# A change to a kernel

A Trainium2 kernel in raw Bass. Each change is traced through the code before it is run; then its result is given, and at the end why.

## The inputs

From the reference program:

~~~python
kernel_name = 'mk_adaln_ffn_d2_seqx_r8_c73b8c'
~~~

The reference program's inputs, by name, type and shape:

~~~text
x: float32 [8, 128, 256]
cond_1: float32 [8, 1]
itok_Bx257_0_4111: int32 [8, 257]
itok_B_37_3939: int32 [8]
L0_cond_Wq: float32 [256, 256]
L0_cond_Wk: float32 [256, 256]
L0_cond_Wv: float32 [256, 256]
L0_cond_Wo: float32 [256, 256]
L0_ffn_norm1_w: float32 [256]
L0_ffn_norm2_w: float32 [256]
L0_ffn_wq: float32 [256, 2048]
L0_ffn_wk: float32 [256, 512]
L0_ffn_wv: float32 [256, 512]
L0_ffn_wo: float32 [2048, 256]
L0_ffn_gate_w: float32 [256, 8]
L0_ffn_w1: float32 [8, 256, 512]
L0_ffn_w3: float32 [8, 256, 512]
L0_ffn_w2: float32 [8, 512, 256]
L1_cond_Wq: float32 [256, 256]
L1_cond_Wk: float32 [128, 256]
L1_cond_Wv: float32 [128, 256]
L1_cond_Wo: float32 [256, 256]
L1_cond_q_norm_scale: float32 [32]
L1_cond_k_norm_scale: float32 [32]
L1_cond_k_blocks: float32 [4112, 4, 16, 32]
L1_cond_v_blocks: float32 [4112, 4, 16, 32]
L1_ffn_gate_w: float32 [256, 8]
L1_ffn_w1: float32 [8, 256, 128]
L1_ffn_b1: float32 [8, 128]
L1_ffn_w2: float32 [8, 128, 256]
L1_ffn_b2: float32 [8, 256]
L1_ffn_shared_w1: float32 [256, 256]
L1_ffn_shared_b1: float32 [256]
L1_ffn_shared_w2: float32 [256, 256]
L1_ffn_shared_b2: float32 [256]
~~~

## The kernel

This version passes the check below. Parts that the changes do not touch are left out, as marked.

~~~python
import concourse.bass as bass
from concourse import mybir
from concourse.alu_op_type import AluOpType as ALU
from contextlib import ExitStack
P = 128
NSEQ, D = 8, 256
KC = D // P
PAIRS = NSEQ // 2
CH, CHD = 16, 16
FH, FKV, FHD = 16, 4, 128
E0, F0 = 8, 512
TILES0 = (2 * NSEQ * P + E0 * (P - 1)) // P
G1, HD1 = 4, 32
C1 = 2
# ... lines 15 to 27 left out
class Banks:
    def __init__(self, uses, before, times):
        self.base = list(before)
        self.per = [0] * 8
        self.at = {}
        for use, bank in uses:
            self.at[use] = (bank, self.per[bank])
            self.per[bank] += 1
        self.after = [b + times * p for b, p in zip(before, self.per)]
    def count(self, it, use):
        bank, k = self.at[use]
        return bank, it * self.per[bank] + (self.base[bank] + k)
# ... lines 40 to 43 left out
        self.after = list(before)
# ... lines 45 to 52 left out
def program(nc, t, out):
# ... lines 54 to 57 left out
    with ctx:
        def sb(name, shape, dt=fp32):
            return ctx.enter_context(nc.sbuf_tensor(name, shape, dt))
        def sem(name):
            return ctx.enter_context(nc.semaphore(name))
# ... lines 63 to 67 left out
        kv_d = nc.dram_tensor("new_kv_rows", [NSEQ * P, D], fp32, kind="Internal").ap()
# ... lines 69 to 73 left out
        ident = c("ident")
# ... lines 75 to 85 left out
        x_in = sb("x_in", [P, 2, D])
# ... lines 87 to 96 left out
        xn = sb("normed", [P, 2, D])
# ... lines 98 to 104 left out
        h_all = sb("h_all", [P, NSEQ, D])
# ... lines 106 to 113 left out
        ms = sb("mean_squares", [P, 4])
# ... lines 115 to 117 left out
        carrier = sb("carrier", [1, 1])
# ... lines 119 to 129 left out
        def wait(eng, s, value):
            if not isinstance(value, int) or value > 0:
                eng.wait_ge(s, value)
        def carry_waits(v):
            v.memset(carrier[0:1, 0:1], 0.0)
        def claim(ph, it, use):
            b, n = ph.count(it, use)
            wait(nc.tensor, bank_free[b], n)
            return bank[b]
        def filled(eng, ph, it, use):
            b, n = ph.count(it, use)
            eng.wait_ge(bank_full[b], n + 1)
            return bank[b]
        def drained(eng, ph, it, use):
            b, n = ph.count(it, use)
            wait(eng, bank_free[b], n + 1)
        def full_sem(ph, use):
            return bank_full[ph.count(0, use)[0]]
        def free_sem(ph, use):
            return bank_free[ph.count(0, use)[0]]
# ... lines 150 to 158 left out
        uses = []
# ... lines 160 to 172 left out
        uses = [(("fv", 0), 5), (("fv", 1), 1)]
# ... lines 174 to 397 left out
        def dve_copy(ph, it, use, dst, src=lambda b: b[:, :]):
# ... lines 399 to 532 left out
        def act_cond_rows(i, s):
            act, a = nc.scalar, nc.scalar
            b = filled(act, Ac, i, ("cY", s))
            wait(act, y_kept, i)
            a.activation(y_sb[:, s, :], b[:, 0:256], ACT.Copy).then_inc(y_copied, 1)
            a.activation(junk, b[:, 0:256], ACT.Square, accum_out=sq[:, s:s + 1]).then_inc(y_squares, 1)
            act.wait_ge(y_squares, i * 2 + (s + 1))
            a.activation(ms[:, s:s + 1], sq[:, s:s + 1], ACT.Copy, scale=1.0 / D, bias=1e-5).then_inc(free_sem(Ac, ("cY", s)), 1)
        def act_swap(it, r):
            act, a = nc.scalar, nc.scalar
            b = filled(act, Af, it, ("rope", r))
            wait(act, rope_done, it * NR + (r - 1))
            a.activation(swapped[0:64, r % 2, :], b[64:128, :], ACT.Copy)
            a.activation(swapped[64:128, r % 2, :], b[0:64, :], ACT.Copy).then_inc(swap_ready, 1)
        def act_tail(i):
            act, a = nc.scalar, nc.scalar
            drained(act, Af, i, "wo")
            for s in range(2):
# ... lines 551 to 553 left out
                a.activation(ms[:, 2 + s:3 + s], sq[:, 2 + s:3 + s], ACT.Copy, scale=1.0 / D, bias=1e-5).then_inc(h_mean, 1)
        def A_act(it, ffn, cond, tail):
            act, a = nc.scalar, nc.scalar
            for t_ in range(STEPS_A):
# ... lines 558 to 560 left out
                if ffn and t_ == 0:
# ... lines 562 to 564 left out
                    a.activation(y_keep, y_sb[:, :, :], ACT.Copy).then_inc(y_kept, 1)
                    for s in range(2):
                        b = filled(act, Af, it, ("fv", s))
                        a.activation(fv[:, s, :], b[:, :], ACT.Copy).then_inc(free_sem(Af, ("fv", s)), 1)
# ... lines 569 to 580 left out
                if ffn and 0 <= u - 1 < NU:
                    b = filled(act, Af, it, ("fO", u - 1))
                    a.activation(foT[:, (u - 1) % 2, :], b[:, :], ACT.Copy).then_inc(free_sem(Af, ("fO", u - 1)), 1)
        def A_pool(it, ffn, cond, tail):
            pool, g = nc.gpsimd, nc.gpsimd
            for t_ in range(STEPS_A):
# ... lines 587 to 590 left out
                if ffn:
                    for r in ropes_of(t_):
                        pool.wait_ge(swap_ready, it * NR + (r + 1))
                        sw = swapped[:, r % 2, :].rearrange("p (a b) -> p a b", a=4)
                        g.tensor_tensor(sw, sw, sin_b.unsqueeze(1).broadcast_to([P, 4, P]), ALU.mult).then_inc(sin_ready, 1)
# ... lines 596 to 599 left out
        def A_run(eng, body):
            body(-1, ffn=False, cond=True, tail=False)
            if eng is nc.tensor:
                eng.wait_ge(attn_w_loaded, 64)
            body(0, ffn=True, cond=True, tail=False)
            if eng is nc.vector:
                eng.wait_ge(zero_filled, ZERO_FILLS * 16)
# ... lines 607 to 610 left out
        B = Banks([("rank", 0)], after_A, 1)
# ... lines 612 to 614 left out
        p12 = sb("route_probs", [P, 2, NSEQ])
# ... lines 616 to 619 left out
        slots_i = sb("slots", [P, 2, NSEQ], i32)
# ... lines 621 to 624 left out
        x2_all = fqT[:, :, :, :].rearrange("p a b c -> p (a b c)").rearrange("p (b d) -> p b d", b=NSEQ)
# ... lines 626 to 628 left out
        x2_all_ready = sem("x2_all_ready")
# ... lines 630 to 657 left out
        def B_dve():
# ... lines 659 to 664 left out
            drained(dve, Af, PAIRS - 1, "logit")
# ... lines 666 to 670 left out
            last.then_inc(x2_all_ready, 1)
# ... lines 672 to 690 left out
            v.tensor_copy(slots_i[:, :, :], slots_f[:, :, :]).then_inc(slots_ready, 1)
# ... lines 692 to 699 left out
            nc.vector.memset(carrier[0:1, 0:1], 0.0).then_inc(free_sem(B, "rank"), 1)
        def B_pe():
# ... lines 702 to 706 left out
            te.matmul(b[:, 64:128], c("ones"), m, start=True, stop=True).then_inc(full_sem(B, "rank"), 1)
# ... lines 708 to 711 left out
        def B_pool():
            pool = nc.gpsimd
            pool.wait_ge(slots_ready, 1)
            pool.wait_ge(x2_all_ready, 1)
            pool.wait_ge(zero_filled, ZERO_FILLS * 16)
            for b in range(NSEQ):
                for i in range(2):
                    nc.gpsimd.indirect_dma_start(
                        out=xs_d, out_offset=bass.IndirectOffsetOnAxis(ap=slots_i[:, i, b:b + 1], axis=0),
                        in_=x2_all[:, b, :], in_offset=None).then_inc(scattered, 16)
# ... lines 722 to 770 left out
        def places_pool():
            pool, g = nc.gpsimd, nc.gpsimd
            pool.wait_ge(table_at_ready, 1)
            for n in range(2 * NSEQ):
                g.indirect_dma_start(out=block_no[:, n:n + 1], out_offset=None, in_=t["table"],
                                     in_offset=bass.IndirectOffsetOnAxis(ap=table_at[:, n:n + 1], axis=0)).then_inc(table_read, 16)
# ... lines 777 to 789 left out
        def cache_pool():
            for name, at in (("k_blocks", 0), ("v_blocks", P)):
                rows = t[name].rearrange("n g o d -> (n g o) d")
                for b in range(NSEQ):
                    for i in range(G1):
                        nc.gpsimd.indirect_dma_start(
                            out=kv_old[:, b, at + i * HD1:at + (i + 1) * HD1], out_offset=None, in_=rows,
                            in_offset=bass.IndirectOffsetOnAxis(ap=cache_at[:, i, b:b + 1], axis=0)).then_inc(cache_read, 16)
        C = TileBanks(B.after, TILES0)
# ... lines 799 to 805 left out
        row_stored = [sem("row_stored0"), sem("row_stored1")]
        STEPS = (TILES0 - 1) // 2
        def C_pe_step(j, k, more=True):
# ... lines 809 to 811 left out
            drained(pe, C, j, ("xT", k))
            def half(use, w):
# ... lines 814 to 817 left out
                last.then_inc(full_sem(C, (use, k)), 1)
# ... lines 819 to 826 left out
        def C_transpose_rows(j, k):
            pe, te = nc.tensor, nc.tensor
            wait(pe, row_loaded[k % 2], (j + (k // 2 + 1)) * 16)
# ... lines 830 to 832 left out
            last.then_inc(full_sem(C, ("xT", k)), 1)
        def C_transpose_hidden(j, k):
            pe, te = nc.tensor, nc.tensor
            drained(pe, C, j, ("gate", k))
# ... lines 837 to 839 left out
            last.then_inc(full_sem(C, ("hT", k)), 1)
        def C_down(j, k):
            pe, te = nc.tensor, nc.tensor
            e = pe.value_load(tile_e[0:1, bass.ds(j * 2 + k, 1)], min_val=0, max_val=E0 - 1)
            drained(pe, C, j, ("hT", k))
            b = claim(C, j, ("down", k))
            for q in range(F0 // P):
                last = te.matmul(b[:, 0:256], hidT[:, k % 2, q, :], w2e[:, bass.ds(e, 1), q, :],
                                 start=(q == 0), stop=(q == F0 // P - 1))
            last.then_inc(full_sem(C, ("down", k)), 1)
        def C_rowsT_copy(j, k):
            b = filled(nc.vector, C, j, ("xT", k))
            for q in range(KC):
                last = nc.vector.tensor_scalar(rowsT[:, k % 2, q, :], b[:, q * P:(q + 1) * P], norm2[:, q:q + 1], None, ALU.mult)
            last.then_inc(free_sem(C, ("xT", k)), 1)
        def last_writer(j, k):
            v = nc.vector
            col = bass.ds(j * 2 + (k - 1), 1)
            n = j * 4 + 2 * (k - 1)
            wait(v, winner_step, n)
            v.scalar_tensor_tensor(winner_tmp, written, place[:, col], row_no, ALU.is_equal, ALU.mult).then_inc(winner_step, 1)
            v.wait_ge(winner_step, n + 1)
            v.tensor_reduce(winner[:, col], winner_tmp, AX.X, ALU.max).then_inc(winner_step, 1)
        def C_hidT_copy(j, k):
            b = filled(nc.vector, C, j, ("hT", k))
            nc.vector.tensor_copy(hidT[:, k % 2, :, :].rearrange("p a b -> p (a b)"), b[:, :]).then_inc(free_sem(C, ("hT", k)), 1)
        def C_dve_step(j, k, more=True):
            dve, v = nc.vector, nc.vector
            if k > 0 or not isinstance(j, int) or j > 0:
                C_hidT_copy(j, k - 1)
            b = filled(dve, C, j, ("gate", k))
            drained(dve, C, j, ("up", k))
            v.tensor_tensor(hid[:, k % 2, :], silu[:, k % 2, :], b[:, :], ALU.mult).then_inc(free_sem(C, ("gate", k)), 1)
# ... lines 873 to 876 left out
        def C_act_down(j, k):
            act = nc.scalar
            b = filled(act, C, j, ("down", k))
            if k >= 2 or not isinstance(j, int) or j > 0:
                wait(act, row_stored[k % 2], (j + k // 2) * 16)
            nc.scalar.activation(rows_out[:, k % 2, :], b[:, 0:256], ACT.Copy).then_inc(free_sem(C, ("down", k)), 1)
        def C_act_step(j, k):
            act = nc.scalar
            b = filled(act, C, j, ("up", k))
            if k >= 2 or not isinstance(j, int) or j > 0:
                drained(act, C, j, ("gate", k - 2))
            nc.scalar.activation(silu[:, k % 2, :], b[:, :], ACT.Silu).then_inc(free_sem(C, ("up", k)), 1)
            if k > 0 or not isinstance(j, int) or j > 0:
                C_act_down(j, k - 1)
        def C_load(j, k):
            sp = nc.sync
            if k >= 2 or not isinstance(j, int) or j > 0:
                filled(sp, C, j, ("xT", k - 2))
            sp.dma_start(rows_in[:, k % 2, :], xs_d[bass.ds((j * 2 + k) * P, P), :]).then_inc(row_loaded[k % 2], 16)
        def C_store(j, k):
            sp = nc.sync
            drained(sp, C, j, ("down", k))
            sp.dma_start(ys_d[bass.ds((j * 2 + k) * P, P), :], rows_out[:, k % 2, :]).then_inc(row_stored[k % 2], 16)
        def C_run(eng, first, step, last):
            first()
            step(0, 1)
            step(0, 2)
            with eng.Fori(1, STEPS - 1) as j:
                step(j, 1)
# ... lines 906 to 916 stand in the diff
        qkv_rows = swapped
        norm_w = cqT[:, :, :].rearrange("p a b -> p (a b)")
        w_qkv = fv[:, :, :].rearrange("p s n -> p (s n)").rearrange("p (c n) -> p c n", c=KC)
        w1_1 = w_c[:, :, :, :].rearrange("p a b c -> p (a b c)").rearrange("p (e c n) -> p e c n", e=E1, c=KC)
# ... lines 921 to 923 left out
        wo_1 = foT[:, 0, :].rearrange("p (c n) -> p c n", c=C1)
        small = foT[:, 1, :]
        b1_s = small[:, 0:8]
        sb1_s = small[:, 8:10]
        gate1 = small[:, 16:32].rearrange("p (c n) -> p c n", c=KC)
        b2_s = small[0:9, 64:320]
        qT_all = fqT[:, :, :, :].rearrange("p a b c -> p (a b c)").rearrange("p (c b q) -> p c b q", c=C1, b=NSEQ)
# ... lines 931 to 937 stand in the diff
        x_again = sem("x_loaded_again")
        sq_ready = sem("qk_squares_ready")
        ms_step = sem("qk_mean_squares_step")
        ms_ready = sem("qk_mean_squares_ready")
        rqk_ready = sem("qk_rstd_ready")
        qn_step = sem("qk_norm_step")
        qn_ready = sem("qk_normed")
        qsin_ready = sem("qk_sine_part_ready")
        v_copied = sem("new_v_copied")
# ... lines 947 to 1072 stand in the diff
            for b in (2 * p, 2 * p + 1):
                for dst, col in ((kv_old, NSEQ + b), (kv_new, b)):
                    nc.gpsimd.indirect_dma_start(
                        out=dst[:, b, :], out_offset=None, in_=kv_d,
                        in_offset=bass.IndirectOffsetOnAxis(ap=winner_i[:, col:col + 1], axis=0),
                        bounds_check=NSEQ * P - 1, oob_is_err=False).then_inc(kv_gathered[b], 16)
        def winners_dve():
# ... lines 1080 to 1082 left out
            v.tensor_scalar(winner_f[:, :], winner[:, 0:16], 0.0, 4096.0, ALU.is_equal, ALU.mult).then_inc(winner_step, 1)
            dve.wait_ge(winner_step, n + 1)
            v.scalar_tensor_tensor(winner_i[:, :], winner[:, 0:16], -1.0, winner_f[:, :], ALU.add, ALU.add).then_inc(winner_ready, 1)
        def E_pe(p):
            pe, te = nc.tensor, nc.tensor
            b = claim(E, 0, ("kT", p))
            for s in range(2):
                pe.wait_ge(kv_gathered[2 * p + s], 32)
                for i, src in enumerate((kv_old, kv_new)):
                    last = te.transpose(b[:, (2 * s + i) * P:(2 * s + i + 1) * P], src[:, 2 * p + s, 0:P], ident)
            last.then_inc(full_sem(E, ("kT", p)), 1)
        def E_dve(p):
            b = filled(nc.vector, E, 0, ("kT", p))
            nc.vector.tensor_copy(kT_all[:, 2 * p:2 * p + 2, :].rearrange("p a b -> p (a b)"), b[:, :])\
                .then_inc(free_sem(E, ("kT", p)), 1)
# ... lines 1098 to 1100 left out
        uses = []
        for n in range(STEPS_F):
            if n < NL:
                uses.append((("S", n), n % 2))
            if 0 <= n - 2 < NL:
                uses.append((("T", n - 2), 3))
            if n - 3 in (0, 4):
                uses.append((("O", (n - 3) // 4), (2, 4)[(n - 3) // 4]))
            uses += {8: [(("OT", 0), 2)], 9: [(("Y", 0), 2)], 10: [(("XT", 0), 2)], 11: [(("OT", 1), 4)],
                     12: [(("Y", 1), 4)], 13: [(("XT", 1), 4)], 14: [("logit", 3)]}.get(n, [])
        Fa = Banks(uses, E.after, PAIRS)
        uses = [(("H", 0), 5), (("H", 1), 6), (("H", 2), 7), (("H", 3), 5), ("SH", 6), ("gatesT", 7), ("SY", 5)]
        uses += [(("E", e), (6, 7, 5)[e % 3]) for e in range(E1)]
        Fm = Banks(uses, E.after, PAIRS)
        def wf(at, n):
            return w13f[:, 8192 + at:8192 + at + n]
        q_s = wf(0, 512).rearrange("p (c s q) -> p c s q", c=C1, s=2)
# ... lines 1118 to 1141 left out
        def F_pool(it, att, moe):
# ... lines 1143 to 1147 left out
            if isinstance(i, int):
                drained(pool, E, 0, ("kT", i))
# ... lines 1150 to 1159 left out
        def pe_l1_scores(i, n):
# ... lines 1161 to 1167 left out
            last.then_inc(full_sem(Fa, ("S", n)), 1)
        def pe_l1_transpose(i, n):
# ... lines 1170 to 1174 left out
            last.then_inc(full_sem(Fa, ("T", n)), 1)
        def pe_l1_values(i, n):
# ... lines 1177 to 1187 left out
            last.then_inc(l1_pv if g < 3 else full_sem(Fa, ("O", s)), 1)
        def pe_attention(i, n):
            pe, te = nc.tensor, nc.tensor
            def transpose_rows(use, s, src):
# ... lines 1192 to 1194 left out
                last.then_inc(full_sem(Fa, (use, s)), 1)
# ... lines 1196 to 1205 left out
            if n in (9, 12):
# ... lines 1207 to 1210 left out
                last.then_inc(full_sem(Fa, ("Y", s)), 1)
# ... lines 1212 to 1214 left out
            if n == 14:
# ... lines 1216 to 1222 left out
                last.then_inc(full_sem(Fa, "logit"), 1)
        def pe_experts(it, n):
            pe, te = nc.tensor, nc.tensor
            if n == 1:
                for hp in range(4):
# ... lines 1228 to 1232 left out
                    last.then_inc(full_sem(Fm, ("H", hp)), 1)
# ... lines 1234 to 1238 left out
                last.then_inc(full_sem(Fm, "SH"), 1)
            if n == 2:
# ... lines 1241 to 1244 left out
                last.then_inc(full_sem(Fm, "gatesT"), 1)
            if n == 3:
# ... lines 1247 to 1253 left out
                last.then_inc(full_sem(Fm, "SY"), 1)
            if n in DOWNS:
# ... lines 1256 to 1260 left out
                last.then_inc(full_sem(Fm, ("E", e)), 1)
# ... lines 1262 to 1267 left out
        def dve_masks(i):
# ... lines 1269 to 1271 left out
            for s in range(2):
# ... lines 1273 to 1276 left out
                v.tensor_tensor(mask_s[:, s, 0:P], mask_s[:, s, 0:P], c("older"), ALU.add).then_inc(mask_ready, 1)
            dve.wait_ge(mask_ready, i * 2 + 2)
        def dve_l1_max(i, n):
# ... lines 1280 to 1282 left out
            wait(dve, l1_probs, i * NL + (n - 1))
# ... lines 1284 to 1288 left out
            last.then_inc(free_sem(Fa, ("S", n)), 1)
            drained(dve, Fa, i, ("S", n))
            v.tensor_scalar(neg_max[:, n % 3, 0:C1], row_max[:, n % 2, 0:C1], -(256.0 ** -0.5), None, ALU.mult).then_inc(l1_max, 1)
        def dve_l1_probsT(i, n):
# ... lines 1293 to 1300 left out
            v.tensor_copy(probsT[:, n % 2, :], b[:, :]).then_inc(free_sem(Fa, ("T", n)), 1)
        def dve_attention(i, n):
            dve, v = nc.vector, nc.vector
            def halves_copy(use, s, dst):
                b = filled(dve, Fa, i, (use, s))
                v.tensor_copy(dst[:, :, s * P:(s + 1) * P], b[:, 0:256].rearrange("p (a b) -> p a b", a=2))\
                    .then_inc(free_sem(Fa, (use, s)), 1)
# ... lines 1308 to 1313 left out
            if n in (7, 10):
# ... lines 1315 to 1319 left out
                v.tensor_tensor(o_sb[:, s, :].rearrange("p (h d) -> p h d", h=8), b[:, 0:256].rearrange("p (h d) -> p h d", h=8),
                                row_inv[:, s, 0:8].unsqueeze(2).broadcast_to([P, 8, HD1]), ALU.mult).then_inc(free_sem(Fa, ("O", s)), 1)
# ... lines 1322 to 1328 left out
        def dve_gates(it):
# ... lines 1330 to 1336 left out
            v.tensor_copy(lg1, b[:, 0:16].rearrange("p (s e) -> p s e", s=2)).then_inc(free_sem(Fa, "logit"), 1)
# ... lines 1338 to 1344 left out
            v.tensor_tensor(gates[:, :, 0:E1], gates[:, :, 0:E1], gtmp, ALU.add).then_inc(gates_ready, 1)
            assert steps[0] == GATE_STEPS
        def dve_experts(it, n):
# ... lines 1348 to 1350 left out
            if n == 2:
                b = filled(dve, Fm, it, "gatesT")
                v.tensor_copy(gatesT, b[0:9, 0:256].rearrange("p (s q) -> p s q", s=2)).then_inc(free_sem(Fm, "gatesT"), 1)
            if n == 4:
                b = filled(dve, Fm, it, "SY")
                v.tensor_tensor(acc[:, :, :], b[:, :].rearrange("p (s d) -> p s d", s=2), h_all[:, bass.ds(it * 2, 2), :], ALU.add)\
                    .then_inc(free_sem(Fm, "SY"), 1)
                drained(dve, Fm, it, "SY")
                dve.wait_ge(gates_ready, it + 1)
            if n in DOWNS:
                e = DOWNS[n]
                b = filled(dve, Fm, it, ("E", e))
                if e > 0:
                    drained(dve, Fm, it, ("E", e - 1))
                if e == E1 - 1:
                    wait(dve, out_stored, it * 16)
# ... lines 1367 to 1369 left out
                last.then_inc(free_sem(Fm, ("E", e)), 1)
# ... lines 1371 to 1376 left out
        def act_attention(i, n):
# ... lines 1378 to 1388 left out
            if n in (9, 12):
                s = (n - 9) // 3
                b = filled(act, Fa, i, ("Y", s))
                a.activation(y_sb[:, s, :], b[:, 0:256], ACT.Copy).then_inc(free_sem(Fa, ("Y", s)), 1)
        def act_experts(it):
# ... lines 1394 to 1396 left out
            for hp in range(4):
# ... lines 1398 to 1401 left out
                last.then_inc(free_sem(Fm, ("H", hp)), 1)
# ... lines 1403 to 1405 left out
            last.then_inc(free_sem(Fm, "SH"), 1)
# ... lines 1407 to 1412 left out
        def F_store(it):
            sp = nc.sync
            drained(sp, Fm, it, ("E", E1 - 1))
            sp.dma_start(out[bass.ds(it * 2, 2), :, :].rearrange("s p d -> p s d"), out_s[:, :, :]).then_inc(out_stored, 16)
        def F_run(eng, keys, body):
            keys(0)
            body(-1, att=True, moe=False)
            for p in range(1, PAIRS):
                keys(p)
            body(0, att=True, moe=True)
            if eng is nc.gpsimd:
                for p in range(2, PAIRS):
                    drained(eng, E, 0, ("kT", p))
                    for s in range(2):
                        eng.wait_ge(kv_gathered[2 * p + s], 32)
            with eng.Fori(1, PAIRS - 1) as it:
                body(it, att=True, moe=True)
            body(PAIRS - 1, att=False, moe=True)
        def loop(eng, body, n):
            body(0)
            with eng.Fori(1, n) as it:
                body(it)
        block = ctx.enter_context(nc.Block())
        @block.sync
        def _(sp):
            sp.dma_start(const[:, :], t["const"]).then_inc(consts_loaded, 16)
            sp.dma_start(kvl[:, :], t["kv_lens"].rearrange("(o n) -> o n", o=1).broadcast_to([P, NSEQ])).then_inc(kvl_loaded, 16)
            sp.dma_start(x_in[:, :, :], t["x"][0:2, :, :].rearrange("s p d -> p s d")).then_inc(x_loaded, 16)
            for i, n in enumerate(("cWq", "cWk", "cWv", "cWo")):
                sp.dma_start(w_c[:, i, :, :], t[n].rearrange("(c p) n -> p c n", p=P)).then_inc(cond_w_loaded, 16)
            sp.dma_start(beta[:, :], t["cond_1"].rearrange("b o -> o b").broadcast_to([P, NSEQ])).then_inc(cond_w_loaded, 16)
# ... lines 1444 to 1452 left out
            for a in range(0, TILES0, ZERO_TILES):
                z = min(a + ZERO_TILES, TILES0)
                sp.dma_start(zero_rows[:, a:z, :], kv_old[:, 0:z - a, :]).then_inc(zero_filled, 16)
            sp.wait_ge(kvl_loaded, 16)
            for b in range(NSEQ):
                n = sp.value_load(kvl[0:1, b:b + 1], min_val=0, max_val=NBLK * BLOCK - P)
                sp.dma_start(cs_all[:, b, :], t["rope"][bass.ds(n, P), :]).then_inc(rope_loaded, 16)
            def next_x(it):
                filled(sp, Ac, it, "xT")
                sp.dma_start(x_in[:, :, :], t["x"][bass.ds((it + 1) * 2, 2), :, :].rearrange("s p d -> p s d"))\
# ... lines 1463 to 1467 left out
            with sp.Fori(1, PAIRS - 1) as it:
                next_x(it)
            drained(sp, Af, PAIRS - 1, "logit")
            for e in range(E0):
                sp.dma_start(w2e[:, e, :, :], t["w2"][e, :, :].rearrange("(c p) n -> p c n", p=P)).then_inc(w2_loaded, 16)
            sp.wait_ge(scattered, 16 * 2 * NSEQ)
            C_load(0, 0)
            C_load(0, 1)
            C_load(0, 2)
            def step(j, k):
# ... lines 1478 to 1483 stand in the diff
            sp.dma_start(w2_1, t["l1w2"].rearrange("e p n -> p e n")).then_inc(l1_loaded, 16)
            sp.dma_start(sw1, t["sw1"].rearrange("(c p) n -> p c n", p=P)).then_inc(l1_loaded, 16)
            sp.dma_start(sw2, t["sw2"].rearrange("(c p) n -> p c n", p=P)).then_inc(l1_loaded, 16)
            sp.dma_start(wo_1, t["Wo1"].rearrange("(c p) n -> p c n", p=P)).then_inc(l1_loaded, 16)
# ... lines 1488 to 1492 left out
            step(0, 2)
            with sp.Fori(1, STEPS - 1) as j:
                step(j, 1)
                step(j, 2)
# ... lines 1497 to 1507 stand in the diff
            sp.wait_ge(kv_stored, 16 * NSEQ)
            sp.wait_ge(zero_filled, ZERO_FILLS * 16)
            sp.wait_ge(scattered, 16 * 2 * NSEQ)
            sp.wait_ge(written_out, 16)
            sp.wait_ge(out_stored, 16 * PAIRS)
        @block.gpsimd
        def _(pool):
            nc.gpsimd.memset(neg_half[:, :], -0.5).then_inc(neg_half_ready, 1)
# ... lines 1516 to 1518 left out
            A_run(pool, A_pool)
            pool.wait_ge(slots_ready, 1)
            pool.wait_ge(written_out, 16)
            nc.gpsimd.dma_start(written, wl_d.rearrange("(o n) -> o n", o=1).broadcast_to([P, NSEQ * P])).then_inc(written_in, 16)
# ... lines 1523 to 1531 stand in the diff
            F_run(pool, E_pool, F_pool)
        @block.scalar
        def _(act):
            act.wait_ge(beta_ready, 1)
            A_run(act, A_act)
            B_act()
# ... lines 1538 to 1544 stand in the diff
        def _(dve):
            dve.wait_ge(consts_loaded, 16)
            places_dve()
            dve.wait_ge(cond_w_loaded, 128)
            nc.vector.tensor_scalar(beta[:, :], beta[:, :], 4.0, CHD ** -0.5, ALU.min, ALU.mult).then_inc(beta_ready, 1)
# ... lines 1550 to 1554 left out
                C_dve_step(0, 0)
            C_run(dve, first, C_dve_step, lambda: (C_dve_step(STEPS - 1, 2, more=False), C_hidT_copy(STEPS - 1, 2)))
            winners_dve()
            dve.wait_ge(l1_loaded, 16 * 12)
# ... lines 1559 to 1566 stand in the diff
            pe.wait_ge(consts_loaded, 16)
            pe.wait_ge(cond_w_loaded, 128)
            A_run(pe, A_pe)
            B_pe()
            pe.wait_ge(expert_w_loaded, 16 * 2 * E0)
            pe.wait_ge(tile_e_ready, 1)
            def first():
                C_transpose_rows(0, 0)
                C_pe_step(0, 0)
                pe.wait_ge(w2_loaded, 16 * E0)
# ... lines 1577 to 1583 stand in the diff
    i = np.arange(P)
    a["ident"][:] = np.eye(P)
    a["causal"][:] = np.where(i[None, :] <= i[:, None], 0.0, NEG)
    a["older"][:] = np.where(i[None, :] > i[:, None], 0.0, NEG)
# ... lines 1588 to 1597 left out
    a["tile_no"][:] = np.repeat(np.arange(TILES0), E0)[None, :]
# ... lines 1599 to 1602 left out
    return np.ascontiguousarray(np.concatenate([a[k] for k in CONST_COLS], axis=1))
def kernel(**inputs):
# ... lines 1605 to 1616 left out
    wq1 = g["L1_cond_Wq"].reshape(G1, C1, HD1, D).transpose(1, 0, 2, 3).reshape(D, D)
    arrays["Wqkv1"] = np.ascontiguousarray(np.concatenate([wq1, g["L1_cond_Wk"], g["L1_cond_Wv"]], axis=0).T)
    arrays["Wo1"] = np.ascontiguousarray(g["L1_cond_Wo"].reshape(D, G1, C1, HD1).transpose(2, 1, 3, 0).reshape(D, D))
# ... lines 1620 to 1626 left out
    inv = (1.0 / np.float32(10000.0) ** (np.arange(HD1 // 2, dtype=np.float32) / np.float32(HD1 // 2))).astype(np.float32)
    ang = np.arange(NBLK * BLOCK, dtype=np.float32)[:, None] * inv[None, :]
    arrays["rope"] = np.concatenate([np.cos(ang), np.sin(ang)], axis=1).astype(np.float32)
# ... lines 1630 to 1635 left out
~~~

## The check

Each version is built for the chip and then run in the instruction-level simulator with its race detector on. The run must end, and the outputs must be finite and agree with the reference within bounds. A version can fail by a data race, a semaphore race, a deadlock, NaN or inf, wrong values, a read of memory that it has not written, or a refusal by the build. The simulator fills memory that was never written with NaN and refuses most reads of bytes that still belong to an earlier tile.

## Change 1, to the kernel above

~~~diff
--- before.py
+++ after.py
@@ -906,11 +906,17 @@
                 step(j, 2)
             step(STEPS - 1, 1)
             last()
-        Dp = Banks([("x1T", 0), (("qkv", 0), 1), (("qkv", 1), 2), (("qT", 0), 3), (("qT", 1), 4)], C.after, PAIRS)
+        uses = []
+        for s_ in range(2):
+            uses += [(("x1T", s_), (0, 5)[s_]), (("qkv", s_), 1 + s_)]
+        Da = Banks(uses, C.after, PAIRS)
+        Db = Banks([(("qT", 0), 3), (("qT", 1), 4)], C.after, PAIRS)
+        after_D = [max(a, b) for a, b in zip(Da.after, Db.after)]
         w13f = w13[:, :, :, :, :].rearrange("p a e c f -> p (a e c f)")
         y_rows = [w13f[:, i * 2048:(i + 1) * 2048].rearrange("p (b d) -> p b d", b=NSEQ) for i in range(2)]
         x1_s = y_sb
         x1T = xT
+        x_all = x2_all
         sq_rows = masked
         qn = probs
         qn_sin = oT[:, :, :].rearrange("p a b -> p (a b)")
@@ -931,7 +937,8 @@
         NQK = 12
         ssq = sb("qk_sum_squares", [P, 2, 16])
         rqk = sb("qk_rstd", [P, 2, 16])
-        y_gathered = sem("expert_rows_gathered")
+        y_gathered = [sem("expert_rows_gathered%d" % p) for p in range(PAIRS)]
+        x_added = sem("x_added")
         x1_step = sem("x1_step")
         x1_ready = sem("x1_rows_ready")
         x1_kept = sem("x1_rows_kept")
@@ -947,126 +954,182 @@
         rows_ready = sem("qkv_rows_ready")
         kv_stored = sem("new_kv_stored")
         norm_w_ready = sem("qk_norm_weights_ready")
-        def D_gather():
+        def D_add_x():
+            pool, g = nc.gpsimd, nc.gpsimd
+            pool.wait_ge(x_again, 16)
+            pool.wait_ge(x2_all_ready, 1)
+            g.tensor_tensor(h_all[:, :, :], h_all[:, :, :], x_all[:, :, :], ALU.add).then_inc(x_added, 1)
+        def D_gather(p):
             pool = nc.gpsimd
-            for i in range(2):
-                tiles = (TILES0 + 1 - i) // 2
-                pool.wait_ge(row_stored[i], 16 * tiles)
-            for b in range(NSEQ):
+            if p == 0:
+                for i in range(2):
+                    pool.wait_ge(row_stored[i], 16 * ((TILES0 + 1 - i) // 2))
+            for b in (2 * p, 2 * p + 1):
                 for i in range(2):
                     nc.gpsimd.indirect_dma_start(
                         out=y_rows[i][:, b, :], out_offset=None, in_=ys_d,
-                        in_offset=bass.IndirectOffsetOnAxis(ap=slots_i[:, i, b:b + 1], axis=0)).then_inc(y_gathered, 16)
-        def D_pe(it):
-            pe, te = nc.tensor, nc.tensor
-            pe.wait_ge(x1_ready, it * 2 + 2)
-            b = claim(Dp, it, "x1T")
-            for k in range(KC):
-                for s in range(2):
-                    last = te.transpose(b[:, (k * 2 + s) * P:(k * 2 + s + 1) * P], x1_s[:, s, k * P:(k + 1) * P], ident)
-            last.then_inc(full_sem(Dp, "x1T"), 1)
-            drained(pe, Dp, it, "x1T")
+                        in_offset=bass.IndirectOffsetOnAxis(ap=slots_i[:, i, b:b + 1], axis=0)).then_inc(y_gathered[p], 16)
+        def D_pe(it, qkv, rot):
+            pe, te = nc.tensor, nc.tensor
             for s in range(2):
-                b = claim(Dp, it, ("qkv", s))
-                for k in range(KC):
-                    last = te.matmul(b[:, :], x1T[:, k, s * P:(s + 1) * P], w_qkv[:, k, :], start=(k == 0), stop=(k == KC - 1))
-                last.then_inc(full_sem(Dp, ("qkv", s)), 1)
-            for s in range(2):
-                pe.wait_ge(rows_ready, it * 2 + (s + 1))
-                b = claim(Dp, it, ("qT", s))
-                for k in range(C1):
-                    last = te.transpose(b[:, k * P:(k + 1) * P], qkv_rows[:, s, k * P:(k + 1) * P], ident)
-                last.then_inc(full_sem(Dp, ("qT", s)), 1)
-        def D_dve(it):
+                if qkv:
+                    i = it + 1
+                    pe.wait_ge(x1_ready, i * 2 + (s + 1))
+                    b = claim(Da, i, ("x1T", s))
+                    for k in range(KC):
+                        last = te.transpose(b[:, k * P:(k + 1) * P], x1_s[:, s, k * P:(k + 1) * P], ident)
+                    last.then_inc(full_sem(Da, ("x1T", s)), 1)
+                    drained(pe, Da, i, ("x1T", s))
+                    b = claim(Da, i, ("qkv", s))
+                    for k in range(KC):
+                        last = te.matmul(b[:, :], x1T[:, k, s * P:(s + 1) * P], w_qkv[:, k, :], start=(k == 0), stop=(k == KC - 1))
+                    last.then_inc(full_sem(Da, ("qkv", s)), 1)
+                if rot:
+                    pe.wait_ge(rows_ready, it * 2 + (s + 1))
+                    b = claim(Db, it, ("qT", s))
+                    for k in range(C1):
+                        last = te.transpose(b[:, k * P:(k + 1) * P], qkv_rows[:, s, k * P:(k + 1) * P], ident)
+                    last.then_inc(full_sem(Db, ("qT", s)), 1)
+        def D_dve(it, qkv, rot):
             dve, v = nc.vector, nc.vector
-            dve.wait_ge(x_again, it * 16 + 16)
-            if not isinstance(it, int) or it > 0:
-                dve.wait_ge(x1_kept, it)
-            for s in range(2):
-                n = it * 6 + 3 * s
-                v.tensor_tensor(x1_s[:, s, :], x_in[:, s, :], h_all[:, bass.ds(it * 2 + s, 1), :].rearrange("p a b -> p (a b)"),
-                                ALU.add).then_inc(x1_step, 1)
-                for i in range(2):
-                    dve.wait_ge(x1_step, n + (i + 1))
-                    v.scalar_tensor_tensor(x1_s[:, s, :], y_rows[i][:, bass.ds(it * 2 + s, 1), :].rearrange("p a b -> p (a b)"),
-                                           p12[:, i, bass.ds(it * 2 + s, 1)], x1_s[:, s, :], ALU.mult, ALU.add)\
-                        .then_inc(x1_step if i == 0 else x1_ready, 1)
-                    if i == 1:
-                        v.memset(carrier[0:1, 0:1], 0.0).then_inc(x1_step, 1)
-            b = filled(dve, Dp, it, "x1T")
-            v.tensor_copy(x1T[:, :, :].rearrange("p a b -> p (a b)"), b[:, :]).then_inc(free_sem(Dp, "x1T"), 1)
-            for s in range(2):
-                dve.wait_ge(sq_ready, it * 2 + (s + 1))
+            def x1(i, s):
+                if isinstance(i, int):
+                    dve.wait_ge(y_gathered[i], 64)
+                if not isinstance(i, int) or i > 0:
+                    dve.wait_ge(x1_kept, i * 2 + (s - 1))
+                    drained(dve, Da, i - 1, ("x1T", s))
+                seq = bass.ds(i * 2 + s, 1)
+                rows = x1_s[:, s, :]
+                v.scalar_tensor_tensor(rows, y_rows[0][:, seq, :].rearrange("p a b -> p (a b)"), p12[:, 0, seq],
+                                       h_all[:, seq, :].rearrange("p a b -> p (a b)"), ALU.mult, ALU.add).then_inc(x1_step, 1)
+                dve.wait_ge(x1_step, i * 2 + (s + 1))
+                v.scalar_tensor_tensor(rows, y_rows[1][:, seq, :].rearrange("p a b -> p (a b)"), p12[:, 1, seq], rows,
+                                       ALU.mult, ALU.add).then_inc(x1_ready, 1)
+            def x1T_copy(i, s):
+                b = filled(dve, Da, i, ("x1T", s))
+                v.tensor_copy(x1T[:, :, s * P:(s + 1) * P], b[:, 0:256].rearrange("p (k t) -> p k t", k=KC))\
+                    .then_inc(free_sem(Da, ("x1T", s)), 1)
+            def mean_squares(i, s):
+                n = i * 2 + (s + 1)
+                dve.wait_ge(sq_ready, n)
                 v.tensor_reduce(ssq[:, s, 0:NQK], sq_rows[:, s, 0:NQK * HD1].rearrange("p (h d) -> p h d", d=HD1), AX.X, ALU.add)\
                     .then_inc(ms_step, 1)
-                dve.wait_ge(ms_step, it * 2 + (s + 1))
+                dve.wait_ge(ms_step, n)
                 v.tensor_scalar(ssq[:, s, 0:NQK], ssq[:, s, 0:NQK], 1.0 / HD1, 1e-6, ALU.mult, ALU.add).then_inc(ms_ready, 1)
-            for s in range(2):
-                dve.wait_ge(rqk_ready, it * 2 + (s + 1))
-                b = filled(dve, Dp, it, ("qkv", s))
-                dve.wait_ge(v_copied, it * 2 + (s + 1))
+            def normed(s):
+                n = it * 2 + (s + 1)
+                dve.wait_ge(rqk_ready, n)
+                b = filled(dve, Da, it, ("qkv", s))
+                dve.wait_ge(v_copied, n)
                 q = qn[:, s, 0:NQK * HD1]
                 v.tensor_tensor(q.rearrange("p (h d) -> p h d", d=HD1), b[:, 0:NQK * HD1].rearrange("p (h d) -> p h d", d=HD1),
-                                rqk[:, s, 0:NQK].unsqueeze(2).broadcast_to([P, NQK, HD1]), ALU.mult).then_inc(free_sem(Dp, ("qkv", s)), 1)
-                drained(dve, Dp, it, ("qkv", s))
+                                rqk[:, s, 0:NQK].unsqueeze(2).broadcast_to([P, NQK, HD1]), ALU.mult).then_inc(free_sem(Da, ("qkv", s)), 1)
+                drained(dve, Da, it, ("qkv", s))
                 v.tensor_tensor(q, q, norm_w[:, 0:NQK * HD1], ALU.mult).then_inc(qn_ready, 1)
-                dve.wait_ge(qn_ready, it * 2 + (s + 1))
-                if not isinstance(it, int) or it > 0:
-                    dve.wait_ge(kv_stored, (it * 2 + (s - 1)) * 16 if s == 1 else it * 32)
+                dve.wait_ge(qn_ready, n)
                 q4 = q.rearrange("p (h a d) -> p h a d", a=2, d=HD1 // 2)
                 cs = cs_all[:, bass.ds(it * 2 + s, 1), :].rearrange("p a b -> p (a b)")
-                sq4 = sq_rows[:, s, 0:NQK * HD1].rearrange("p (h a d) -> p h a d", a=2, d=HD1 // 2)
                 for a in range(2):
-                    last = v.tensor_tensor(sq4[:, :, a, :], q4[:, :, a, :],
+                    last = v.tensor_tensor(cos4(s)[:, :, a, :], q4[:, :, a, :],
                                            cs[:, 0:HD1 // 2].unsqueeze(1).broadcast_to([P, NQK, HD1 // 2]), ALU.mult)
                 last.then_inc(qn_step, 1)
-                dve.wait_ge(qn_step, it * 2 + (s + 1))
-                dve.wait_ge(qsin_ready, it * 2 + (s + 1))
+            def rotated(s):
+                n = it * 2 + (s + 1)
+                dve.wait_ge(qn_step, n)
+                dve.wait_ge(qsin_ready, n)
+                if not isinstance(it, int) or it > 0:
+                    dve.wait_ge(kv_stored, it * 32 + (s - 1) * 16)
+                    drained(dve, Db, it - 1, ("qT", s))
                 r4 = qkv_rows[:, s, 0:NQK * HD1].rearrange("p (h a d) -> p h a d", a=2, d=HD1 // 2)
-                n4 = qn_sin4(s)
-                v.tensor_tensor(r4[:, :, 0, :], sq4[:, :, 0, :], n4[:, :, 1, :], ALU.subtract)
-                v.tensor_tensor(r4[:, :, 1, :], sq4[:, :, 1, :], n4[:, :, 0, :], ALU.add).then_inc(rows_ready, 1)
+                v.tensor_tensor(r4[:, :, 0, :], cos4(s)[:, :, 0, :], sin4(s)[:, :, 1, :], ALU.subtract)
+                v.tensor_tensor(r4[:, :, 1, :], cos4(s)[:, :, 1, :], sin4(s)[:, :, 0, :], ALU.add).then_inc(rows_ready, 1)
+            def qT_copy(s):
+                b = filled(dve, Db, it, ("qT", s))
+                v.tensor_copy(qT_all[:, :, bass.ds(it * 2 + s, 1), :].rearrange("p c b q -> p c (b q)"),
+                              b[:, 0:256].rearrange("p (c q) -> p c q", c=C1)).then_inc(free_sem(Db, ("qT", s)), 1)
+            if qkv:
+                x1(it + 1, 0)
+            if rot:
+                mean_squares(it, 1)
+                normed(0)
+            if qkv:
+                x1T_copy(it + 1, 0)
+            if rot:
+                rotated(0)
+            if qkv:
+                x1(it + 1, 1)
+            if rot:
+                qT_copy(0)
+                normed(1)
+            if qkv:
+                x1T_copy(it + 1, 1)
+                mean_squares(it + 1, 0)
+            if rot:
+                rotated(1)
+                qT_copy(1)
+        def cos4(s):
+            return w13f[:, 5120 + 512 * s:5120 + 512 * s + NQK * HD1].rearrange("p (h a d) -> p h a d", a=2, d=HD1 // 2)
+        def sin4(s):
+            return w13f[:, 4096 + 512 * s:4096 + 512 * s + NQK * HD1].rearrange("p (h a d) -> p h a d", a=2, d=HD1 // 2)
+        def D_act(it, qkv, rot):
+            act, a = nc.scalar, nc.scalar
+            if not qkv:
+                return
+            i = it + 1
             for s in range(2):
-                b = filled(dve, Dp, it, ("qT", s))
-                v.tensor_copy(qT_all[:, :, bass.ds(it * 2 + s, 1), :].rearrange("p c b q -> p c (b q)"),
-                              b[:, 0:256].rearrange("p (c q) -> p c q", c=C1)).then_inc(free_sem(Dp, ("qT", s)), 1)
-        def qn_sin4(s):
-            return w13f[:, 4096 + 512 * s:4096 + 512 * s + NQK * HD1].rearrange("p (h a d) -> p h a d", a=2, d=HD1 // 2)
-        def D_act(it):
-            act, a = nc.scalar, nc.scalar
-            act.wait_ge(x1_ready, it * 2 + 2)
-            a.activation(h_all[:, bass.ds(it * 2, 2), :].rearrange("p a b -> p (a b)"),
-                         x1_s[:, :, :].rearrange("p a b -> p (a b)"), ACT.Copy).then_inc(x1_kept, 1)
-            for s in range(2):
-                b = filled(act, Dp, it, ("qkv", s))
-                if s == 0:
-                    wait(act, rows_ready, it * 2)
-                wait(act, kv_stored, it * 32)
+                n = i * 2 + (s + 1)
+                act.wait_ge(x1_ready, n)
+                a.activation(h_all[:, bass.ds(i * 2 + s, 1), :].rearrange("p a b -> p (a b)"), x1_s[:, s, :], ACT.Copy)\
+                    .then_inc(x1_kept, 1)
+                b = filled(act, Da, i, ("qkv", s))
+                if not isinstance(i, int) or i > 0:
+                    act.wait_ge(ms_step, n - 2)
                 a.activation(sq_rows[:, s, 0:NQK * HD1], b[:, 0:NQK * HD1], ACT.Square).then_inc(sq_ready, 1)
+                if not isinstance(i, int) or i > 0:
+                    act.wait_ge(kv_stored, (i * 2 + (s - 1)) * 16)
                 a.activation(qkv_rows[:, s, NQK * HD1:], b[:, NQK * HD1:], ACT.Copy).then_inc(v_copied, 1)
-        def D_pool(it):
+        def D_pool(it, qkv, rot):
             pool, g = nc.gpsimd, nc.gpsimd
-            for s in range(2):
-                pool.wait_ge(ms_ready, it * 2 + (s + 1))
+            def rstds(i, s):
+                pool.wait_ge(ms_ready, i * 2 + (s + 1))
                 g.tensor_tensor(rqk[:, s, 0:NQK], ssq[:, s, 0:NQK], neg_half[:, 0:NQK], ALU.pow).then_inc(rqk_ready, 1)
-            for s in range(2):
+            def sines(s):
                 pool.wait_ge(qn_ready, it * 2 + (s + 1))
                 q4 = qn[:, s, 0:NQK * HD1].rearrange("p (h a d) -> p h a d", a=2, d=HD1 // 2)
                 cs = cs_all[:, bass.ds(it * 2 + s, 1), :].rearrange("p a b -> p (a b)")
                 for a in range(2):
-                    last = g.tensor_tensor(qn_sin4(s)[:, :, a, :], q4[:, :, a, :],
+                    last = g.tensor_tensor(sin4(s)[:, :, a, :], q4[:, :, a, :],
                                            cs[:, HD1 // 2:].unsqueeze(1).broadcast_to([P, NQK, HD1 // 2]), ALU.mult)
                 last.then_inc(qsin_ready, 1)
-        def D_store(it):
+            if rot:
+                rstds(it, 1)
+                sines(0)
+                sines(1)
+            if qkv:
+                rstds(it + 1, 0)
+        def D_store(it, qkv, rot):
             sp = nc.sync
-            if not isinstance(it, int) or it < PAIRS - 1:
-                sp.wait_ge(x1_ready, it * 2 + 2)
-                sp.dma_start(x_in[:, :, :], t["x"][bass.ds((it + 1) * 2, 2), :, :].rearrange("s p d -> p s d")).then_inc(x_again, 16)
-            for s in range(2):
+            for s in range(2 if rot else 0):
                 sp.wait_ge(rows_ready, it * 2 + (s + 1))
                 sp.wait_ge(v_copied, it * 2 + (s + 1))
                 sp.dma_start(kv_d[bass.ds((it * 2 + s) * P, P), :], qkv_rows[:, s, 256:512]).then_inc(kv_stored, 16)
-        E = Banks([(("kT", p), (0, 5, 6, 7)[p]) for p in range(PAIRS)], Dp.after, 1)
+        def D_run(eng, body):
+            if eng is nc.gpsimd:
+                D_gather(0)
+                D_gather(1)
+            body(-1, qkv=True, rot=False)
+            if eng is nc.gpsimd:
+                D_gather(2)
+            body(0, qkv=True, rot=True)
+            if eng is nc.gpsimd:
+                D_gather(3)
+            if eng is nc.vector:
+                for p in range(2, PAIRS):
+                    eng.wait_ge(y_gathered[p], 64)
+            with eng.Fori(1, PAIRS - 1) as it:
+                body(it, qkv=True, rot=True)
+            body(PAIRS - 1, qkv=False, rot=True)
+        E = Banks([(("kT", p), (0, 5, 6, 7)[p]) for p in range(PAIRS)], after_D, 1)
         kT_all = w_qo[:, 0:2048].rearrange("p (b k) -> p b k", b=NSEQ)
         kv_gathered = [sem("kv_gathered%d" % b) for b in range(NSEQ)]
         def E_pool(p):
@@ -1478,6 +1541,7 @@
                 C_load(j, k + 2)
                 C_store(j, k - 1)
             step(0, 1)
+            sp.dma_start(x_all[:, :, :], t["x"].rearrange("s p d -> p s d")).then_inc(x_again, 16)
             sp.dma_start(w_qkv, t["Wqkv1"].rearrange("(c p) n -> p c n", p=P)).then_inc(l1_loaded, 16)
             sp.dma_start(norm_w[:, 0:NQK * HD1], t["qk_scale"].rearrange("(o n) -> o n", o=1).broadcast_to([P, NQK * HD1])).then_inc(l1_loaded, 16)
             sp.dma_start(w1_1, t["l1w1"].rearrange("e (c p) n -> p e c n", p=P)).then_inc(l1_loaded, 16)
@@ -1497,11 +1561,7 @@
             C_store(STEPS - 1, 0)
             C_store(STEPS - 1, 1)
             C_store(STEPS - 1, 2)
-            sp.dma_start(x_in[:, :, :], t["x"][0:2, :, :].rearrange("s p d -> p s d")).then_inc(x_again, 16)
-            D_store(0)
-            with sp.Fori(1, PAIRS - 1) as it:
-                D_store(it)
-            D_store(PAIRS - 1)
+            D_run(sp, D_store)
             loop(sp, F_store, PAIRS)
             for i in range(2):
                 sp.wait_ge(row_stored[i], 16 * ((TILES0 + 1 - i) // 2))
@@ -1523,9 +1583,9 @@
             nc.gpsimd.dma_start(row_no, t["row_no"].rearrange("(o n) -> o n", o=1).broadcast_to([P, NSEQ * P])).then_inc(written_in, 16)
             B_pool()
             cache_pool()
-            D_gather()
+            D_add_x()
             pool.wait_ge(rope_loaded, 16 * NSEQ)
-            loop(pool, D_pool, PAIRS)
+            D_run(pool, D_pool)
             pool.wait_ge(winner_ready, 1)
             pool.wait_ge(cache_read, 16 * 2 * NSEQ * G1)
             pool.wait_ge(kv_stored, 16 * NSEQ)
@@ -1538,7 +1598,7 @@
             def first():
                 C_act_step(0, 0)
             C_run(act, first, C_act_step, lambda: (C_act_step(STEPS - 1, 2), C_act_down(STEPS - 1, 2)))
-            loop(act, D_act, PAIRS)
+            D_run(act, D_act)
             act.wait_ge(l1_loaded, 16 * 12)
             F_run(act, lambda p: None, F_act)
         @block.vector
@@ -1559,8 +1619,8 @@
             dve.wait_ge(rope_loaded, 16 * NSEQ)
             nc.vector.tensor_scalar(norm_w[:, 0:NQK * HD1], norm_w[:, 0:NQK * HD1], 1.0, None, ALU.add).then_inc(norm_w_ready, 1)
             dve.wait_ge(norm_w_ready, 1)
-            dve.wait_ge(y_gathered, 16 * 2 * NSEQ)
-            loop(dve, D_dve, PAIRS)
+            dve.wait_ge(x_added, 1)
+            D_run(dve, D_dve)
             F_run(dve, E_dve, F_dve)
         @block.tensor
         def _(pe):
@@ -1577,7 +1637,7 @@
             C_run(pe, first, C_pe_step, lambda: (C_pe_step(STEPS - 1, 2, more=False), C_transpose_hidden(STEPS - 1, 2),
                                                  C_down(STEPS - 1, 2)))
             pe.wait_ge(l1_loaded, 16 * 12)
-            loop(pe, D_pe, PAIRS)
+            D_run(pe, D_pe)
             F_run(pe, E_pe, F_pe)
 def constants(np):
     a = {k: np.zeros((P, w), np.float32) for k, w in CONST_COLS.items()}
~~~

### Trace

1. Diff, hunk by hunk.
- 906: `Dp` becomes `Da` (x1T in banks 0 and 5, qkv in 1 and 2) and `Db` (qT in 3 and 4). `after_D` is the per-bank maximum, and `x_all = x2_all`.
- 931: `y_gathered` becomes four semaphores, and `x_added` is new.
- 947: the D bodies are skewed: pair `it+1` runs x1/qkv while pair `it` runs norm/rotate. `D_add_x` is new. Cosine products move to `w13f[5120..6016)`. Waits on `kv_stored`, `x1_kept` and `ms_step` change.
- 1478: all of x is loaded into `x_all` after C's `step(0, 1)`.
- 1497 to 1577: call sites use `D_run`, and DVE waits `x_added`.

2. `x_all` shares the `fqT` bytes with `x2_all` and `qT_all`. Can the load overwrite rows still being scattered? SP passes `sp.wait_ge(scattered, 16 * 2 * NSEQ)` before any C_load, so all 16 scatters have ended. The last reader of `x_all` is Pool's add, and `dve.wait_ge(x_added, 1)` precedes every `qT_copy`. `x_again` now has one DMA and one wait of 16. These bytes are ordered.

3. `D_add_x` writes `h_all` on GpSimd, with all operands in SBUF, which that engine may touch. It waits `x2_all_ready`, which sits on the last DVE write of x2. The lines that read `h_all` there are left out. Pool needs `x_again`, which needs only C's first step on SP. C's printed waits need nothing that Pool issues after this point, so no cycle shows.

4. Gathers: pair p has 2 sequences × 2 = 4 DMAs on `y_gathered[p]`, and each wait asks for 64, the total. x1(0) waits for [0] and x1(1) for [1]. Before the loop DVE waits for [2] and [3], and the loop uses i=2,3. Pool issues D_gather(3) after body(0), whose last need is `ms_ready` for (1,0). DVE gives that inside body(0) before reaching its wait on [3]. The gather's writes into w13 follow `row_stored` totals of 12 and 11 tiles (TILES0=23), after PE's last C reads.

5. Bank counts: each Da and Db use occurs once per pair in its own bank, so pair i is base+i and after is base+4. body(-1) claims i=0 and the loop at it=1,2 claims i=2,3. body(3) claims only Db 3. The maximum gives base+4 for banks 0 to 5, which is what E needs for banks 0 and 5.

6. `x1_s[:, s]`: is it rewritten under PE or ACT? x1(1,0) waits `x1_kept` ≥ 1, and x1(1,1) waits ≥ 2, the matching copies. `drained(dve, Da, i - 1, ("x1T", s))` covers PE's transposes. `x1_step` counts one per (i,s), and the wait i*2+s+1 matches. `x1T[s]` is rewritten after `normed(s)` saw qkv(it,s) full, so PE's matmuls are done.

7. Small buffers. `sq_rows[s]` is reused after `ms_step` n-2, the reduction of (i-1,s). `ssq[s]` is rewritten after `rqk_ready` was seen in `normed`. `rqk[:,0]` is rewritten by Pool after `ms_ready` for (i,0), which DVE raises after `normed(0)` read it. `sin4` and `qn` are ordered by `qn_ready` and `qsin_ready`. `cos4` is written and read by DVE with the `qn_step` wait between. In the qkv banks ACT is done before DVE reads, through `v_copied`.

8. Deadlock, middle trip it=1. DVE x1(2,0) uses counts from body(0). `mean_squares(1,1)` needs ACT's Square(1,1), which ACT reaches after `kv_stored` 16, and SP supplies that from `rows_ready` 1. PE waits `x1T_copy(2,0)`, which follows `normed(0)` on DVE, and that needs Pool's rstd(1,0) from body(0). `rotated(0)` needs `kv_stored` 16 and `drained(Db, 0)`. All of these come earlier, so it moves.

9. `kv_stored`: how many stores can be in flight when a partial count is waited for? SP runs
`sp.wait_ge(rows_ready, it * 2 + (s + 1))`, `sp.wait_ge(v_copied, it * 2 + (s + 1))`, then the DMA with `.then_inc(kv_stored, 16)`, for s=0 and s=1. It has no wait on `kv_stored` between them.
ACT at i=1, s=0 waits `act.wait_ge(kv_stored, (i * 2 + (s - 1)) * 16)` = 16. DVE at it=1, s=0 waits `it * 32 + (s - 1) * 16` = 16. Both mean store (0,0) is finished.

10. Could something hold store (0,1) back until (0,0) is complete? It needs `rows_ready` 2, from `rotated(1)` in DVE body(0), and `v_copied` 2, from ACT's i=0 pass. For it=0, `rotated` skips its `kv_stored` wait. The DVE instructions before it are x1(1,1) needing `x1_kept` 2, `qT_copy(0)`, `normed(1)`, `x1T_copy(1,1)` and `mean_squares(1,0)`. The last needs ACT's Square(1,0), which stands before ACT's wait for 16. Nothing on that chain needs `v_copied` 3 or any value of `kv_stored`. So store (0,1) may be issued while (0,0) is in flight and while ACT still waits.

11. Does one queue order the two stores? The Trainium skill's page DMA: Bandwidth & Descriptors says completion is not FIFO per issuing engine. It also says two in-flight DMAs sharing a semaphore can let an intermediate wait pass early. So the 16 can be met by increments of (0,1), in part or whole. ACT could then overwrite `qkv_rows[:, 0, 384:]`, and DVE the K half, while store (0,0) still reads columns 256:512. The removed waits were `it * 32` for ACT and DVE at s=0, and `(it * 2 + (s - 1)) * 16` = it*32 at s=1: always every store issued so far. The new waits at s=0 are one store short. The printed C code splits `row_loaded` and `row_stored` by parity, so there each in-flight slot has its own semaphore.

12. At s=1 both waits ask for i*32 (ACT) or it*32 (DVE), the total through (it-1,1). Store (it,0) cannot yet be issued at ACT's wait, since `rotated(0)` of that pair follows. At DVE's s=1 wait, store (it,0) may already be out, so that wait is likely ambiguous as well.

13. Weighing: buffers, banks, gathers and progress close in the printed lines. The partial waits on `kv_stored` do not close, and the ambiguity exists in the ordering graph on every schedule. The overwrite of rows follows from the same hole. Forecast: the race detector reports a semaphore race on `kv_stored`, first at the wait for 16.

Verdict before the run: it fails with a semaphore race (chance of passing: 14 in 100).

### Result

The version failed with a semaphore race.

~~~text
SemaphoreRace: SP (I-327) increments semaphore 189:new_kv_stored from 16 to 32 and is not ordered after Activation (I-1803)'s wait for it >= 16, which can be met by SP (I-324) (incremented it to 16) and also by this update: on hardware the wait may pass after either.
~~~

## Trying a fix

Steps 9 to 11 found this: SP's I-327 is store (0,1), raising `new_kv_stored` from 16 to 32; Activation's I-1803 is the i=1, s=0 wait for 16, meant for I-324, store (0,0). Give each `qkv_rows` half its own completion semaphore; give DVE's partial wait the same.

~~~diff
--- before.py
+++ after.py
@@ -953,5 +953,5 @@
         v_copied = sem("new_v_copied")
         rows_ready = sem("qkv_rows_ready")
-        kv_stored = sem("new_kv_stored")
+        kv_stored = [sem("new_kv_stored0"), sem("new_kv_stored1")]
         norm_w_ready = sem("qk_norm_weights_ready")
         def D_add_x():
@@ -1039,5 +1039,5 @@
                 dve.wait_ge(qsin_ready, n)
                 if not isinstance(it, int) or it > 0:
-                    dve.wait_ge(kv_stored, it * 32 + (s - 1) * 16)
+                    dve.wait_ge(kv_stored[s], it * 16)
                     drained(dve, Db, it - 1, ("qT", s))
                 r4 = qkv_rows[:, s, 0:NQK * HD1].rearrange("p (h a d) -> p h a d", a=2, d=HD1 // 2)
@@ -1087,5 +1087,5 @@
                 a.activation(sq_rows[:, s, 0:NQK * HD1], b[:, 0:NQK * HD1], ACT.Square).then_inc(sq_ready, 1)
                 if not isinstance(i, int) or i > 0:
-                    act.wait_ge(kv_stored, (i * 2 + (s - 1)) * 16)
+                    act.wait_ge(kv_stored[s], i * 16)
                 a.activation(qkv_rows[:, s, NQK * HD1:], b[:, NQK * HD1:], ACT.Copy).then_inc(v_copied, 1)
         def D_pool(it, qkv, rot):
@@ -1113,5 +1113,5 @@
                 sp.wait_ge(rows_ready, it * 2 + (s + 1))
                 sp.wait_ge(v_copied, it * 2 + (s + 1))
-                sp.dma_start(kv_d[bass.ds((it * 2 + s) * P, P), :], qkv_rows[:, s, 256:512]).then_inc(kv_stored, 16)
+                sp.dma_start(kv_d[bass.ds((it * 2 + s) * P, P), :], qkv_rows[:, s, 256:512]).then_inc(kv_stored[s], 16)
         def D_run(eng, body):
             if eng is nc.gpsimd:
@@ -1566,5 +1566,6 @@
             for i in range(2):
                 sp.wait_ge(row_stored[i], 16 * ((TILES0 + 1 - i) // 2))
-            sp.wait_ge(kv_stored, 16 * NSEQ)
+            for s in range(2):
+                sp.wait_ge(kv_stored[s], 16 * PAIRS)
             sp.wait_ge(zero_filled, ZERO_FILLS * 16)
             sp.wait_ge(scattered, 16 * 2 * NSEQ)
@@ -1589,5 +1590,6 @@
             pool.wait_ge(winner_ready, 1)
             pool.wait_ge(cache_read, 16 * 2 * NSEQ * G1)
-            pool.wait_ge(kv_stored, 16 * NSEQ)
+            for s in range(2):
+                pool.wait_ge(kv_stored[s], 16 * PAIRS)
             F_run(pool, E_pool, F_pool)
         @block.scalar
~~~

Store (i,s) waits for `v_copied` and `rows_ready` of (i,s), which follow the ACT and DVE waits for i*16 on `kv_stored[s]`. Only i stores can then meet those waits, and each wait needs the same store as before, so no new cycle arises. The final totals are 64 each. One more semaphore is used, likely within the 256 on the core, of which some are reserved. A fault in left-out lines, or one hidden by this stop, is the remaining risk. Chance of passing: 85 in 100.

The patched version passed the check.

The pass confirms that the split closes the reported race and that no other fault shows in the simulator; the patched version was not run on a chip. It cures the fault: each partial wait on `kv_stored[s]` can be met only by the i earlier stores of its own slot. The skewed loops stay whole, no overlap is given up, and one more semaphore is used. DVE's hunk was not tested alone.

## Why change 1 failed

A partial wait on a DMA semaphore is sound only if each increment that it does not count is ordered after the wait, or after the increments that it counts. Store (0,1) was ordered after neither: it could be issued before the wait for 16 passed and while store (0,0) was in flight.

In the kernel before the change, the first such wait of each pair, on ACT and on DVE, asked `it * 32`, the total of all earlier pairs, before any store of the new pair could be issued.

A chip can be harmed too: two DMAs in flight on one semaphore can pass an intermediate wait early, and ACT and DVE could then overwrite `qkv_rows[:, s, 256:512]` while it is being read.

The trace in hindsight. The verdict was right, by the right cause; steps 9 to 11 decided it.

Step 11 is false in "always every store issued so far": the earlier DVE wait at s=1 asked `it * 32` when store (it,0) could already be out. It was safe because DVE's s=0 wait had already passed at that value, before store (it,0) could be issued.

Step 12 is false in "Store (it,0) cannot yet be issued at ACT's wait". For ACT's pair i, `rotated(0)` needs Square(i,1), which stands before that wait, and the store needs `v_copied` i*2+1, but not the copy behind the wait. So store (i,0) can be out, and ACT's s=1 wait is ambiguous too; no run tested that wait alone. The patched version has neither s=1 ambiguity.

Step 3 rested partly on left-out lines about `h_all`.

To carry over. When a loop is skewed so that a wait on a shared DMA semaphore asks for less than all stores that may be out, check whether a later store can be issued before that wait passes; if it can, and it is not ordered after the completion of the counted stores either, the count does not identify which store landed.
